# A change to a kernel

A Trainium2 kernel in raw Bass. Each change is traced through the code before it is run; then its result is given, and at the end why.

## The inputs

The reference program's inputs, by name, type and shape:

~~~text
dense_ctx: float32 [512, 16]
ids: int32 [512, 40]
tbl_0: float32 [12500, 32]
tbl_1: float32 [125000, 32]
tbl_2: float32 [1250, 32]
tbl_3: float32 [12500, 32]
tbl_4: float32 [125000, 32]
tbl_5: float32 [1250, 32]
tbl_6: float32 [12500, 32]
tbl_7: float32 [12500, 32]
tbl_8: float32 [12500, 32]
tbl_9: float32 [125000, 32]
tbl_10: float32 [125000, 32]
tbl_11: float32 [12500, 32]
tbl_12: float32 [12500, 32]
tbl_13: float32 [125000, 32]
tbl_14: float32 [1250, 32]
tbl_15: float32 [1250, 32]
tbl_16: float32 [1250, 32]
tbl_17: float32 [12500, 32]
tbl_18: float32 [1000, 32]
tbl_19: float32 [1000, 32]
tbl_20: float32 [1000, 32]
tbl_21: float32 [1000, 32]
tbl_22: float32 [12500, 32]
tbl_23: float32 [1250, 32]
tbl_24: float32 [12500, 32]
tbl_25: float32 [1000, 32]
tbl_26: float32 [1000, 32]
tbl_27: float32 [12500, 32]
tbl_28: float32 [1000, 32]
tbl_29: float32 [1000, 32]
tbl_30: float32 [1250, 32]
tbl_31: float32 [125000, 32]
tbl_32: float32 [12500, 32]
tbl_33: float32 [12500, 32]
tbl_34: float32 [12500, 32]
tbl_35: float32 [1250, 32]
tbl_36: float32 [1000, 32]
tbl_37: float32 [1250, 32]
tbl_38: float32 [1000, 32]
tbl_39: float32 [1000, 32]
W_top1: float32 [796, 512]
b_top1: float32 [512]
W_top2: float32 [512, 256]
b_top2: float32 [256]
W_top3: float32 [256, 1]
L0_rec_bilinear_matrices: float32 [780, 32, 32]
~~~

## The kernel

This version passes the check below.

~~~python
from contextlib import ExitStack
import numpy as np
import concourse.bass as bass
from concourse import mybir
F32 = mybir.dt.float32
F32R = mybir.dt.float32r
I32 = mybir.dt.int32
ALU = mybir.AluOpType
ACT = mybir.ActivationFunctionType
P = 128
H = P // 2
BATCH, FIELDS, DIM = 512, 40, 32
DENSE = 16
HID1, HID2 = 512, 256
BT = BATCH // P
CH = P // DIM
CHUNKS = FIELDS // CH
QUADS = CHUNKS * (CHUNKS + 1) // 2
QZ = DIM // CH
ZC = -(-QUADS // QZ)
NB1, NB2 = HID1 // P, HID2 // P
BLK = 2
PQ = CH * BLK
PIECES = -(-QUADS // PQ)
TCOLS = CH * DIM
QCOLS = CH * TCOLS
FIELD_ORDER = list(range(FIELDS))
GATHER_SLOTS, SPLIT_SLOTS, EMB_SLOTS = 3, 1, 2
PROD_SLOTS = 3
STACK_SLOTS = 2
RAW_SLOTS = 1
PART_SLOTS = 2
STEPS = 1 + CH // 2
LEAD = [0, 0, 0, 0, 0, 0, 0, 0, 1, 4]
assert QUADS % QZ != 0 and (QZ - 1) * CH == DIM - CH
def first_quad(c):
    return c * (c + 1) // 2
def steps_done(c, s):
    return STEPS * c + s + 1
def tiles_of(c, r):
    return min(CH, CH * c + CH - 1 - CH * r)
def walk():
    order = [("turn", 0)]
    for c in range(CHUNKS):
        for r in range(c + 1):
            if c + 1 < CHUNKS and r == c + 1 - LEAD[c + 1]:
                order.append(("turn", c + 1))
            order.append(("quad", c, r))
        if c + 1 < CHUNKS and LEAD[c + 1] == 0:
            order.append(("turn", c + 1))
    return order
def build(nc, ids, tables, m_raw, w1, b1, w2, b2, w3, dense_t, ident, sel_z, sel_dense, out):
    order = walk()
    with ExitStack() as ctx:
        def sb(name, shape, dt=F32):
            return ctx.enter_context(nc.sbuf_tensor(name, shape, dt))
        def sem(name):
            return ctx.enter_context(nc.semaphore(name))
        ids_sb = sb("ids_sb", [P, BT * FIELDS], I32)
        gathered = sb("gathered", [P, GATHER_SLOTS, BT, CH * DIM])
        split = sb("split", [P, SPLIT_SLOTS, BT, CH, 2, DIM], F32R)
        emb_t = sb("emb_t", [P, EMB_SLOTS, BATCH])
        x_stack = sb("x_stack", [P, FIELDS - 1, BATCH], F32R)
        raw = sb("raw", [P, RAW_SLOTS, BLK, QCOLS])
        m_hi = sb("m_hi", [P, PART_SLOTS, BLK, QCOLS], F32R)
        m_lo = sb("m_lo", [P, PART_SLOTS, BLK, QCOLS], F32R)
        m_stack = sb("m_stack", [P, STACK_SLOTS, BLK, CH, QCOLS], F32R)
        prod = sb("prod", [P, PROD_SLOTS, CH, BATCH])
        z_sb = sb("z_sb", [P, ZC, BATCH])
        w1_sb = sb("w1_sb", [P, ZC, HID1])
        w2_sb = sb("w2_sb", [P, NB1, HID2])
        w3_sb = sb("w3_sb", [P, NB2])
        b1_sb = sb("b1_sb", [P, NB1])
        b2_sb = sb("b2_sb", [P, NB2])
        dense_sb = sb("dense_sb", [P, BATCH])
        ident_sb = sb("ident_sb", [P, P])
        ident_r = sb("ident_r", [P, P], F32R)
        sel_z_sb = sb("sel_z_sb", [P, 2 * DIM - CH])
        sel_dense_sb = sb("sel_dense_sb", [P, CH, DIM])
        y_sb = sb("y_sb", [1, BATCH])
        h1_sb = prod[:, (QUADS - 3) % PROD_SLOTS, :, :]
        h2_sb = prod[:, (QUADS - 2) % PROD_SLOTS, 0:NB2, :]
        y_ps = [ctx.enter_context(nc.psum_tensor(f"y_ps{h}", [P, 2, BATCH], F32)) for h in range(2)]
        z_ps = ctx.enter_context(nc.psum_tensor("z_ps", [P, BATCH], F32))
        turn_ps = ctx.enter_context(nc.psum_tensor("turn_ps", [P, BATCH], F32))
        h1a_ps = ctx.enter_context(nc.psum_tensor("h1a_ps", [P, 2, BATCH], F32))
        h1_ps = [h1a_ps[:, 0, :], h1a_ps[:, 1, :], turn_ps[:, :], y_ps[1][:, 1, :]]
        h2_ps = [y_ps[0][:, 0, :], y_ps[0][:, 1, :]]
        ids_landed = sem("ids_landed")
        ident_landed = sem("ident_landed")
        sel_landed = sem("sel_landed")
        w1_landed = sem("w1_landed")
        tail_landed = sem("tail_landed")
        dense_zeroed = sem("dense_zeroed")
        dense_landed = sem("dense_landed")
        rows_landed = [sem(f"rows_landed{c}") for c in range(CHUNKS)]
        raw_landed = [sem(f"raw_landed{s}") for s in range(RAW_SLOTS)]
        stack_landed = [sem(f"stack_landed{s}") for s in range(STACK_SLOTS)]
        ident_rounded = sem("ident_rounded")
        rows_hi = sem("rows_hi")
        rows_lo = sem("rows_lo")
        m_hi_done = sem("m_hi_done")
        m_lo_done = sem("m_lo_done")
        turned = sem("turned")
        copied = sem("copied")
        y_ready = sem("y_ready")
        prod_ready = sem("prod_ready")
        quad_summed = sem("quad_summed")
        z_copied = sem("z_copied")
        h1_ready = sem("h1_ready")
        relu1_act, relu1_dve = sem("relu1_act"), sem("relu1_dve")
        h2_ready = sem("h2_ready")
        relu2_act, relu2_dve = sem("relu2_act"), sem("relu2_dve")
        logit_ready = sem("logit_ready")
        logit_copied = sem("logit_copied")
        out_written = sem("out_written")
        ROWS_INC = 16 * CH * BT
        STACK_INC = 16 * CH * 4
        block = ctx.enter_context(nc.Block())
        @block.sync
        def _(sp):
            def load_raw(k):
                sp.dma_start(raw[:, k % RAW_SLOTS, :, :], m_raw[:, BLK * k:BLK * k + BLK, :]).then_inc(raw_landed[k % RAW_SLOTS], 16)
            sp.dma_start(ids_sb[:, :], ids.rearrange("(t p) f -> p t f", p=P)).then_inc(ids_landed, 16)
            load_raw(0)
            sp.dma_start(ident_sb[:, :], ident).then_inc(ident_landed, 16)
            sp.dma_start(sel_z_sb[:, :], sel_z).then_inc(sel_landed, 16)
            sp.dma_start(sel_dense_sb[:, :, :], sel_dense).then_inc(sel_landed, 16)
            for k in range(PIECES):
                sp.wait_ge(m_lo_done, k + 1)
                if k + RAW_SLOTS < PIECES:
                    load_raw(k + RAW_SLOTS)
                if k >= STACK_SLOTS:
                    sp.wait_ge(y_ready, 2 * PQ * (k - STACK_SLOTS + 1))
                for s in range(CH):
                    src = slice(DIM * s, DIM * s + DIM)
                    for copy in range(4):
                        part = (m_hi, m_hi, m_lo, m_lo)[copy]
                        sp.dma_start(m_stack[DIM * copy:DIM * copy + DIM, k % STACK_SLOTS, :, s, :].bitcast(F32),
                                     part[src, k % PART_SLOTS, :, :].bitcast(F32)
                                     ).then_inc(stack_landed[k % STACK_SLOTS], 16)
                if k == 0:
                    sp.dma_start(w1_sb[:, :, :], w1.rearrange("(c p) n -> p c n", p=P)).then_inc(w1_landed, 16)
                    sp.wait_ge(dense_zeroed, 1)
                    for s in range(CH):
                        sp.dma_start(dense_sb[DIM * s:DIM * s + CH, :], dense_t[s]).then_inc(dense_landed, 16)
                    sp.dma_start(w2_sb[:, :, :], w2.rearrange("(c p) n -> p c n", p=P)).then_inc(tail_landed, 16)
                    sp.dma_start(w3_sb[:, :], w3).then_inc(tail_landed, 16)
                    sp.dma_start(b1_sb[:, :], b1).then_inc(tail_landed, 16)
                    sp.dma_start(b2_sb[:, :], b2).then_inc(tail_landed, 16)
            sp.wait_ge(logit_copied, 1)
            sp.dma_start(out.rearrange("(a b) o -> a (b o)", a=1), y_sb[:, :]).then_inc(out_written, 16)
            sp.wait_ge(out_written, 16)
        @block.gpsimd
        def _(pool):
            pool.memset(dense_sb[:, :], 0.0).then_inc(dense_zeroed, 1)
            pool.wait_ge(ids_landed, 16)
            for c in range(CHUNKS):
                if c >= GATHER_SLOTS:
                    pool.wait_ge(turned, steps_done(c - GATHER_SLOTS, 0))
                    pool.wait_ge(rows_lo, c - GATHER_SLOTS + 1)
                for j in range(CH):
                    f = FIELD_ORDER[CH * c + j]
                    for t in range(BT):
                        pool.indirect_dma_start(
                            out=gathered[:, c % GATHER_SLOTS, t, DIM * j:DIM * j + DIM], out_offset=None,
                            in_=tables[f][:, :],
                            in_offset=bass.IndirectOffsetOnAxis(
                                ap=ids_sb[:, FIELDS * t + f:FIELDS * t + f + 1], axis=0),
                        ).then_inc(rows_landed[c], 16)
        @block.scalar
        def _(act):
            act.wait_ge(ident_landed, 16)
            nc.scalar.copy(ident_r[:, :], ident_sb[:, :]).then_inc(ident_rounded, 1)
            def m_part(k):
                act.wait_ge(raw_landed[k % RAW_SLOTS], 16 * (k // RAW_SLOTS + 1))
                if k >= PART_SLOTS:
                    j = k - PART_SLOTS
                    act.wait_ge(stack_landed[j % STACK_SLOTS], STACK_INC * (j // STACK_SLOTS + 1))
                nc.scalar.copy(m_hi[:, k % PART_SLOTS, :, :], raw[:, k % RAW_SLOTS, :, :]).then_inc(m_hi_done, 1)
            def turn(c):
                act.wait_ge(rows_landed[c], ROWS_INC)
                if c >= SPLIT_SLOTS:
                    act.wait_ge(turned, STEPS * (c - SPLIT_SLOTS + 1))
                nc.scalar.copy(split[:, c % SPLIT_SLOTS, :, :, 0, :],
                               gathered[:, c % GATHER_SLOTS, :, :].rearrange("p t (j d) -> p t j d", d=DIM)
                               ).then_inc(rows_hi, 1)
                act.wait_ge(turned, steps_done(c, 0))
                if c >= EMB_SLOTS:
                    act.wait_ge(prod_ready, 2 * first_quad(c - EMB_SLOTS + 1))
                nc.scalar.copy(emb_t[:, c % EMB_SLOTS, :], turn_ps[:, :]).then_inc(copied, 1)
                for s in range(CH // 2):
                    act.wait_ge(turned, steps_done(c, 1 + s))
                    for j in range(2 * s, min(2 * s + 2, FIELDS - 1 - CH * c)):
                        parts = turn_ps[H * (j % 2):H * (j % 2) + H, :]
                        for copy in range(2):
                            last = nc.scalar.copy(x_stack[H * copy:H * copy + H, CH * c + j, :], parts)
                    last.then_inc(copied, 1)
            for k in range(STACK_SLOTS):
                m_part(k)
            m = 0
            for what in order:
                if what[0] == "turn":
                    turn(what[1])
                    continue
                if m % PQ == PQ - 1 and m // PQ + STACK_SLOTS < PIECES:
                    m_part(m // PQ + STACK_SLOTS)
                if m % QZ == 2 and m > QZ:
                    act.wait_ge(quad_summed, m - 2)
                    nc.scalar.copy(z_sb[:, m // QZ - 1, :], z_ps[:, :]).then_inc(z_copied, 1)
                m += 1
            act.wait_ge(quad_summed, QUADS)
            nc.scalar.copy(z_sb[:, ZC - 1, :], z_ps[:, :]).then_inc(z_copied, 1)
            act.wait_ge(tail_landed, 16 * 4)
            for n in range(0, NB1, 2):
                act.wait_ge(h1_ready, n + 1)
                nc.scalar.activation(h1_sb[:, n, :], h1_ps[n], ACT.Relu, bias=b1_sb[:, n:n + 1]).then_inc(relu1_act, 1)
            act.wait_ge(h2_ready, 1)
            nc.scalar.activation(h2_sb[:, 0, :], h2_ps[0], ACT.Relu, bias=b2_sb[:, 0:1]).then_inc(relu2_act, 1)
            act.wait_ge(logit_ready, 1)
            nc.scalar.copy(y_sb[:, :], z_ps[0:1, :]).then_inc(logit_copied, 1)
        @block.vector
        def _(dve):
            def m_part(k):
                dve.wait_ge(m_hi_done, k + 1)
                nc.vector.tensor_tensor(m_lo[:, k % PART_SLOTS, :, :], raw[:, k % RAW_SLOTS, :, :],
                                        m_hi[:, k % PART_SLOTS, :, :].bitcast(F32), ALU.subtract).then_inc(m_lo_done, 1)
            def turn(c):
                dve.wait_ge(rows_hi, c + 1)
                nc.vector.tensor_tensor(split[:, c % SPLIT_SLOTS, :, :, 1, :],
                                        gathered[:, c % GATHER_SLOTS, :, :].rearrange("p t (j d) -> p t j d", d=DIM),
                                        split[:, c % SPLIT_SLOTS, :, :, 0, :].bitcast(F32),
                                        ALU.subtract).then_inc(rows_lo, 1)
            for k in range(STACK_SLOTS):
                m_part(k)
            m = 0
            for what in order:
                if what[0] == "turn":
                    turn(what[1])
                    continue
                c, r = what[1:]
                if m % PQ == PQ - 1 and m // PQ + STACK_SLOTS < PIECES:
                    m_part(m // PQ + STACK_SLOTS)
                if r == 0:
                    dve.wait_ge(copied, steps_done(c, 0))
                for h in range(2):
                    n = min(2, tiles_of(c, r) - 2 * h)
                    if h == 0 and m >= PROD_SLOTS:
                        dve.wait_ge(quad_summed, m - PROD_SLOTS + 1)
                    dve.wait_ge(y_ready, 2 * m + h + 1)
                    nc.vector.tensor_tensor(prod[:, m % PROD_SLOTS, 2 * h:2 * h + n, :], y_ps[h][:, 0:n, :],
                                            emb_t[:, c % EMB_SLOTS:c % EMB_SLOTS + 1, :].broadcast_to([P, n, BATCH]),
                                            ALU.mult).then_inc(prod_ready, 1)
                m += 1
            dve.wait_ge(tail_landed, 16 * 4)
            for n in range(1, NB1, 2):
                dve.wait_ge(h1_ready, n + 1)
                nc.vector.tensor_scalar(h1_sb[:, n, :], h1_ps[n], b1_sb[:, n:n + 1], 0.0, ALU.add,
                                        ALU.max).then_inc(relu1_dve, 1)
            dve.wait_ge(h2_ready, 2)
            nc.vector.tensor_scalar(h2_sb[:, 1, :], h2_ps[1], b2_sb[:, 1:2], 0.0, ALU.add,
                                    ALU.max).then_inc(relu2_dve, 1)
        @block.tensor
        def _(pe):
            def turn_step(c, s):
                n = steps_done(c, s) - 1
                if n:
                    pe.wait_ge(copied, n)
                if s == 0:
                    pe.wait_ge(rows_landed[c], ROWS_INC)
                if s == 1:
                    pe.wait_ge(rows_lo, c + 1)
                for t in range(BT):
                    cols = turn_ps[:, P * t:P * t + P]
                    if s == 0:
                        mm = nc.tensor.matmul(cols, gathered[:, c % GATHER_SLOTS, t, :], ident_sb[:, :],
                                              start=True, stop=True)
                    else:
                        rows = split[:, c % SPLIT_SLOTS, t, 2 * s - 2:2 * s, :, :].rearrange("p j h d -> p (j h d)")
                        mm = nc.tensor.matmul(cols, rows, ident_r[:, :], start=True, stop=True)
                mm.then_inc(turned, 1)
            def turn(c):
                for s in range(STEPS):
                    turn_step(c, s)
            def bilinear(m, c, r, h):
                k = m // PQ
                if h == 0 and m % PQ == 0:
                    pe.wait_ge(stack_landed[k % STACK_SLOTS], STACK_INC * (k // STACK_SLOTS + 1))
                if h == 0 and r == c:
                    pe.wait_ge(copied, STEPS * (c + 1))
                if m:
                    pe.wait_ge(prod_ready, 2 * (m - 1) + h + 1)
                for t in range(2 * h, min(2 * h + 2, tiles_of(c, r))):
                    mm = nc.tensor.matmul(y_ps[h][:, t - 2 * h, :],
                                          m_stack[:, k % STACK_SLOTS, m % PQ // CH, m % CH, TCOLS * t:TCOLS * t + TCOLS],
                                          x_stack[:, CH * r + t, :], start=True, stop=True)
                mm.then_inc(y_ready, 1)
            def sum_quad(m, tiles):
                k = m % QZ
                if k == 0 and m:
                    pe.wait_ge(z_copied, m // QZ)
                if m == QZ * (ZC - 1):
                    pe.wait_ge(dense_landed, 16 * CH)
                    for q in range(CH):
                        nc.tensor.matmul(z_ps[DIM * q:DIM * q + DIM, :], sel_dense_sb[:, q, :], dense_sb[:, :],
                                         start=True, stop=False)
                pe.wait_ge(prod_ready, 2 * m + 2)
                for t in range(tiles):
                    first = m < QZ * (ZC - 1) and (k == 0 or (m == 1 and t == CH - 1))
                    last = k == QZ - 1 or m == QUADS - 1 or (m == QUADS - 2 and t == CH - 1)
                    mm = nc.tensor.matmul(z_ps[DIM * t:DIM * t + DIM, :],
                                          sel_z_sb[:, CH * (QZ - 1 - k):CH * (QZ - 1 - k) + DIM],
                                          prod[:, m % PROD_SLOTS, t, :], start=first,
                                          stop=last)
                mm.then_inc(quad_summed, 1)
            def hidden1(zc, n):
                pe.wait_ge(z_copied, zc + 1)
                mm = nc.tensor.matmul(h1_ps[n], w1_sb[:, zc, P * n:P * n + P], z_sb[:, zc, :],
                                      start=(zc == 0), stop=(zc == ZC - 1))
                if zc == ZC - 1:
                    mm.then_inc(h1_ready, 1)
            pe.wait_ge(ident_landed, 16)
            pe.wait_ge(ident_rounded, 1)
            last_turn = max(n for n, what in enumerate(order) if what[0] == "turn")
            todo2 = list(range(ZC - 1))
            m = 0
            unsummed = []
            pe.wait_ge(sel_landed, 32)
            for n, what in enumerate(order):
                if what[0] == "turn":
                    turn(what[1])
                    continue
                c, r = what[1:]
                bilinear(m, c, r, 0)
                if len(unsummed) == 2:
                    sum_quad(*unsummed.pop(0))
                bilinear(m, c, r, 1)
                unsummed.append((m, tiles_of(c, r)))
                if m % QZ == 3 and m > QZ:
                    if m // QZ == 1:
                        pe.wait_ge(w1_landed, 16)
                    hidden1(m // QZ - 1, 0)
                    hidden1(m // QZ - 1, 1)
                if n > last_turn and c == CHUNKS - 1 and todo2 and QZ * (todo2[0] + 1) + 2 < m:
                    if todo2[0] == 0:
                        pe.wait_ge(copied, STEPS * CHUNKS)
                    hidden1(todo2.pop(0), 2)
                m += 1
            pe.wait_ge(prod_ready, 2 * (QUADS - 1))
            sum_quad(*unsummed.pop(0))
            for zc in range(2):
                hidden1(zc, 3)
            sum_quad(*unsummed.pop(0))
            for zc in todo2:
                hidden1(zc, 2)
            for zc in range(2, ZC - 1):
                hidden1(zc, 3)
            for n in range(NB1):
                hidden1(ZC - 1, n)
            pe.wait_ge(tail_landed, 16 * 4)
            for k in range(NB1):
                pe.wait_ge((relu1_act, relu1_dve)[k % 2], k // 2 + 1)
                for n in range(NB2):
                    mm = nc.tensor.matmul(h2_ps[n], w2_sb[:, k, P * n:P * n + P], h1_sb[:, k, :],
                                          start=(k == 0), stop=(k == NB1 - 1))
                    if k == NB1 - 1:
                        mm.then_inc(h2_ready, 1)
            for n in range(NB2):
                pe.wait_ge((relu2_act, relu2_dve)[n], 1)
                mm = nc.tensor.matmul(z_ps[0:1, :], w3_sb[:, n:n + 1], h2_sb[:, n, :], start=(n == 0), stop=(n == NB2 - 1))
            mm.then_inc(logit_ready, 1)
def layouts(w_top1, dense_ctx, bilinear):
    pair = {}
    for i in range(FIELDS):
        for j in range(i + 1, FIELDS):
            pair[i, j] = len(pair)
    m_raw = np.zeros((CH, DIM, PIECES * BLK, CH, CH, DIM), bilinear.dtype)
    w1 = np.zeros((ZC * P, w_top1.shape[1]), w_top1.dtype)
    for c in range(CHUNKS):
        for j in range(CH):
            for i in range(CH * c + j):
                m, t = first_quad(c) + i // CH, i % CH
                a, b = FIELD_ORDER[i], FIELD_ORDER[CH * c + j]
                p = pair[min(a, b), max(a, b)]
                m_raw[m % CH, :, m // CH, t, j] = bilinear[p] if a < b else bilinear[p].T
                w1[P * (m // QZ) + DIM * t + CH * (m % QZ) + j] = w_top1[p]
    for f in range(DENSE):
        w1[P * (ZC - 1) + DIM * (f // CH) + DIM - CH + f % CH] = w_top1[len(pair) + f]
    dense_t = np.ascontiguousarray(dense_ctx.T.reshape(CH, CH, BATCH).transpose(1, 0, 2))
    return m_raw.reshape(P, PIECES * BLK, QCOLS), w1, dense_t
def selectors():
    sel_z = np.zeros((P, 2 * DIM - CH), np.float32)
    sel_dense = np.zeros((P, CH, DIM), np.float32)
    for p in range(P):
        sel_z[p, DIM - CH + p // DIM] = 1
    for q in range(CH):
        for s in range(CH):
            sel_dense[DIM * s + q, q, DIM - CH + s] = 1
    return np.eye(P, dtype=np.float32), sel_z, sel_dense
def kernel(**inputs):
    import concourse.bacc as _bacc
    from concourse.bass_utils import run_bass_kernel_spmd as _run
    given = {name: np.asarray(a) for name, a in inputs.items()}
    m_raw, w1, dense_t = layouts(given["W_top1"], given["dense_ctx"], given["L0_rec_bilinear_matrices"])
    ident, sel_z, sel_dense = selectors()
    laid = {"ids": given["ids"]}
    for f in range(FIELDS):
        laid[f"tbl_{f}"] = given[f"tbl_{f}"]
    laid["m_raw"] = m_raw
    laid["w1"] = w1
    laid["b1"] = given["b_top1"].reshape(NB1, P).T
    laid["w2"] = given["W_top2"]
    laid["b2"] = given["b_top2"].reshape(NB2, P).T
    laid["w3"] = given["W_top3"].reshape(NB2, P).T
    laid["dense_t"] = dense_t
    laid["ident"] = ident
    laid["sel_z"] = sel_z
    laid["sel_dense"] = sel_dense
    nc = _bacc.Bacc("TRN2", target_bir_lowering=False, num_devices=1)
    arrays, aps = {}, {}
    for name, a in laid.items():
        a = np.ascontiguousarray(a)
        arrays[f"in_{name}"] = a
        aps[name] = nc.dram_tensor(f"in_{name}", a.shape, mybir.dt.from_np(a.dtype), kind="ExternalInput").ap()
    out = nc.dram_tensor("out_0", (BATCH, 1), F32, kind="ExternalOutput").ap()
    build(nc, aps["ids"], [aps[f"tbl_{f}"] for f in range(FIELDS)], aps["m_raw"], aps["w1"], aps["b1"], aps["w2"],
          aps["b2"], aps["w3"], aps["dense_t"], aps["ident"], aps["sel_z"], aps["sel_dense"], out)
    r = _run(nc, [arrays], core_ids=[0])
    return r.results[0]["out_0"]
~~~

## The check

Each version is built for the chip and then run in the instruction-level simulator with its race detector on. The run must end, and the outputs must be finite and agree with the reference within bounds. A version can fail by a data race, a semaphore race, a deadlock, NaN or inf, wrong values, a read of memory that it has not written, or a refusal by the build. The simulator fills memory that was never written with NaN and refuses most reads of bytes that still belong to an earlier tile.

## Change 1, to the kernel above

~~~diff
--- before.py
+++ after.py
@@ -24,32 +24,55 @@
 PIECES = -(-QUADS // PQ)
 TCOLS = CH * DIM
 QCOLS = CH * TCOLS
-FIELD_ORDER = list(range(FIELDS))
-GATHER_SLOTS, SPLIT_SLOTS, EMB_SLOTS = 3, 1, 2
+SMALL = 1000
+LOOKED = [18, 19, 20, 21, 25, 26, 28, 29]
+FIELD_ORDER = LOOKED + [f for f in range(FIELDS) if f not in LOOKED]
+LC = len(LOOKED) // CH
+KT = -(-SMALL // P)
+ONEHOT_SLOTS = 8
+GATHER_SLOTS, EMB_SLOTS = 3, 2
 PROD_SLOTS = 3
 STACK_SLOTS = 2
 RAW_SLOTS = 1
 PART_SLOTS = 2
 STEPS = 1 + CH // 2
-LEAD = [0, 0, 0, 0, 0, 0, 0, 0, 1, 4]
+LEAD = {c: (0, [0] * STEPS) for c in range(LC, CHUNKS)}
+LEAD[CHUNKS - 2] = (2, [1, 1, 0])
+LEAD[CHUNKS - 1] = (6, [4, 3, 2])
+PARTIAL = 4
 assert QUADS % QZ != 0 and (QZ - 1) * CH == DIM - CH
 def first_quad(c):
     return c * (c + 1) // 2
 def steps_done(c, s):
-    return STEPS * c + s + 1
+    return c + 1 if c < LC else LC + STEPS * (c - LC) + s + 1
 def tiles_of(c, r):
     return min(CH, CH * c + CH - 1 - CH * r)
 def walk():
-    order = [("turn", 0)]
+    order, summed = [], 0
     for c in range(CHUNKS):
         for r in range(c + 1):
-            if c + 1 < CHUNKS and r == c + 1 - LEAD[c + 1]:
-                order.append(("turn", c + 1))
-            order.append(("quad", c, r))
-        if c + 1 < CHUNKS and LEAD[c + 1] == 0:
-            order.append(("turn", c + 1))
+            left = c + 1 - r
+            m = first_quad(c) + r
+            if LC <= c + 1 < CHUNKS:
+                split_at, steps_at = LEAD[c + 1]
+                if left == split_at:
+                    order.append(("split", c + 1))
+                order += [("turn", c + 1, s) for s in range(STEPS) if steps_at[s] == left]
+            order.append(("quad", m, c, r))
+            summed = max(summed, m - 1)
+            if m % PQ == PQ - 1 and m // PQ + STACK_SLOTS < PIECES:
+                order.append(("piece", m // PQ + STACK_SLOTS))
+            if m % QZ == 1 and m > QZ:
+                order.append(("z", m // QZ - 1))
+            if m % QZ == 2 and m > QZ:
+                order += [("hidden", m // QZ - 1, n) for n in range(2)]
+        if LC <= c + 1 < CHUNKS:
+            split_at, steps_at = LEAD[c + 1]
+            if split_at == 0:
+                order += [("flush",), ("split", c + 1)]
+            order += [("turn", c + 1, s) for s in range(STEPS) if steps_at[s] == 0]
     return order
-def build(nc, ids, tables, m_raw, w1, b1, w2, b2, w3, dense_t, ident, sel_z, sel_dense, out):
+def build(nc, ids, ids_rows, small, row_of, tables, m_raw, w1, b1, w2, b2, w3, dense_t, ident, sel_z, sel_dense, sel_emb, out):
     order = walk()
     with ExitStack() as ctx:
         def sb(name, shape, dt=F32):
@@ -58,7 +81,7 @@
             return ctx.enter_context(nc.semaphore(name))
         ids_sb = sb("ids_sb", [P, BT * FIELDS], I32)
         gathered = sb("gathered", [P, GATHER_SLOTS, BT, CH * DIM])
-        split = sb("split", [P, SPLIT_SLOTS, BT, CH, 2, DIM], F32R)
+        split = sb("split", [P, BT, CH, 2, DIM], F32R)
         emb_t = sb("emb_t", [P, EMB_SLOTS, BATCH])
         x_stack = sb("x_stack", [P, FIELDS - 1, BATCH], F32R)
         raw = sb("raw", [P, RAW_SLOTS, BLK, QCOLS])
@@ -77,7 +100,17 @@
         ident_r = sb("ident_r", [P, P], F32R)
         sel_z_sb = sb("sel_z_sb", [P, 2 * DIM - CH])
         sel_dense_sb = sb("sel_dense_sb", [P, CH, DIM])
-        y_sb = sb("y_sb", [1, BATCH])
+        row_of_sb = sb("row_of_sb", [P, KT])
+        sel_emb_sb = sb("sel_emb_sb", [P, 2 * P - DIM])
+        sel_emb_r = sb("sel_emb_r", [P, 2 * P - DIM], F32R)
+        y_sb = emb_t[0:1, CHUNKS % EMB_SLOTS, :]
+        looked_ids = prod[:, :, :, :].rearrange("p a b c -> p (a b c)")[:, 0:len(LOOKED) * BATCH].bitcast(I32)
+        small_sb = z_sb[:, :, :].rearrange("p a b -> p (a b)")[:, 0:len(LOOKED) * KT * DIM].rearrange(
+            "p (f k d) -> p f k d", f=len(LOOKED), k=KT)
+        parts_at, onehot_at = 4 * CH, 6 * CH
+        small_parts = x_stack[:, parts_at:onehot_at, :].rearrange("p a b -> p (a b)").rearrange(
+            "p (f k h d) -> p f k h d", f=len(LOOKED), k=KT, h=2)
+        onehot = x_stack[:, onehot_at:onehot_at + ONEHOT_SLOTS, :]
         h1_sb = prod[:, (QUADS - 3) % PROD_SLOTS, :, :]
         h2_sb = prod[:, (QUADS - 2) % PROD_SLOTS, 0:NB2, :]
         y_ps = [ctx.enter_context(nc.psum_tensor(f"y_ps{h}", [P, 2, BATCH], F32)) for h in range(2)]
@@ -86,6 +119,7 @@
         h1a_ps = ctx.enter_context(nc.psum_tensor("h1a_ps", [P, 2, BATCH], F32))
         h1_ps = [h1a_ps[:, 0, :], h1a_ps[:, 1, :], turn_ps[:, :], y_ps[1][:, 1, :]]
         h2_ps = [y_ps[0][:, 0, :], y_ps[0][:, 1, :]]
+        look_ps = [h1a_ps[:, 0, :], h1a_ps[:, 1, :], z_ps[:, :]]
         ids_landed = sem("ids_landed")
         ident_landed = sem("ident_landed")
         sel_landed = sem("sel_landed")
@@ -96,7 +130,15 @@
         rows_landed = [sem(f"rows_landed{c}") for c in range(CHUNKS)]
         raw_landed = [sem(f"raw_landed{s}") for s in range(RAW_SLOTS)]
         stack_landed = [sem(f"stack_landed{s}") for s in range(STACK_SLOTS)]
-        ident_rounded = sem("ident_rounded")
+        ids_rows_landed = [sem(f"ids_rows_landed{c}") for c in range(LC)]
+        small_landed = sem("small_landed")
+        row_of_landed = sem("row_of_landed")
+        consts_rounded = sem("consts_rounded")
+        small_hi, small_lo = sem("small_hi"), sem("small_lo")
+        onehot_ready = sem("onehot_ready")
+        onehot_used = sem("onehot_used")
+        looked_up = sem("looked_up")
+        looked_copied = sem("looked_copied")
         rows_hi = sem("rows_hi")
         rows_lo = sem("rows_lo")
         m_hi_done = sem("m_hi_done")
@@ -123,7 +165,13 @@
                 sp.dma_start(raw[:, k % RAW_SLOTS, :, :], m_raw[:, BLK * k:BLK * k + BLK, :]).then_inc(raw_landed[k % RAW_SLOTS], 16)
             sp.dma_start(ids_sb[:, :], ids.rearrange("(t p) f -> p t f", p=P)).then_inc(ids_landed, 16)
             load_raw(0)
+            sp.dma_start(row_of_sb[:, :], row_of).then_inc(row_of_landed, 16)
+            sp.dma_start(small_sb, small).then_inc(small_landed, 16)
+            for c in range(LC):
+                sp.dma_start(looked_ids[:, CH * BATCH * c:CH * BATCH * (c + 1)],
+                             ids_rows[c:c + 1, :].broadcast_to([P, CH * BATCH])).then_inc(ids_rows_landed[c], 16)
             sp.dma_start(ident_sb[:, :], ident).then_inc(ident_landed, 16)
+            sp.dma_start(sel_emb_sb[:, :], sel_emb).then_inc(ident_landed, 16)
             sp.dma_start(sel_z_sb[:, :], sel_z).then_inc(sel_landed, 16)
             sp.dma_start(sel_dense_sb[:, :, :], sel_dense).then_inc(sel_landed, 16)
             for k in range(PIECES):
@@ -149,16 +197,16 @@
                     sp.dma_start(b1_sb[:, :], b1).then_inc(tail_landed, 16)
                     sp.dma_start(b2_sb[:, :], b2).then_inc(tail_landed, 16)
             sp.wait_ge(logit_copied, 1)
-            sp.dma_start(out.rearrange("(a b) o -> a (b o)", a=1), y_sb[:, :]).then_inc(out_written, 16)
+            sp.dma_start(out.rearrange("(a b) o -> a (b o)", a=1), y_sb).then_inc(out_written, 16)
             sp.wait_ge(out_written, 16)
         @block.gpsimd
         def _(pool):
             pool.memset(dense_sb[:, :], 0.0).then_inc(dense_zeroed, 1)
             pool.wait_ge(ids_landed, 16)
-            for c in range(CHUNKS):
-                if c >= GATHER_SLOTS:
+            for c in range(LC, CHUNKS):
+                if c - LC >= GATHER_SLOTS:
                     pool.wait_ge(turned, steps_done(c - GATHER_SLOTS, 0))
-                    pool.wait_ge(rows_lo, c - GATHER_SLOTS + 1)
+                    pool.wait_ge(rows_lo, c - LC - GATHER_SLOTS + 1)
                 for j in range(CH):
                     f = FIELD_ORDER[CH * c + j]
                     for t in range(BT):
@@ -170,45 +218,58 @@
                         ).then_inc(rows_landed[c], 16)
         @block.scalar
         def _(act):
-            act.wait_ge(ident_landed, 16)
-            nc.scalar.copy(ident_r[:, :], ident_sb[:, :]).then_inc(ident_rounded, 1)
             def m_part(k):
                 act.wait_ge(raw_landed[k % RAW_SLOTS], 16 * (k // RAW_SLOTS + 1))
                 if k >= PART_SLOTS:
                     j = k - PART_SLOTS
                     act.wait_ge(stack_landed[j % STACK_SLOTS], STACK_INC * (j // STACK_SLOTS + 1))
                 nc.scalar.copy(m_hi[:, k % PART_SLOTS, :, :], raw[:, k % RAW_SLOTS, :, :]).then_inc(m_hi_done, 1)
-            def turn(c):
+            def split_rows(c):
                 act.wait_ge(rows_landed[c], ROWS_INC)
-                if c >= SPLIT_SLOTS:
-                    act.wait_ge(turned, STEPS * (c - SPLIT_SLOTS + 1))
-                nc.scalar.copy(split[:, c % SPLIT_SLOTS, :, :, 0, :],
+                if c > LC:
+                    act.wait_ge(turned, steps_done(c - 1, STEPS - 1))
+                nc.scalar.copy(split[:, :, :, 0, :],
                                gathered[:, c % GATHER_SLOTS, :, :].rearrange("p t (j d) -> p t j d", d=DIM)
                                ).then_inc(rows_hi, 1)
+            def copy_emb(c):
                 act.wait_ge(turned, steps_done(c, 0))
                 if c >= EMB_SLOTS:
                     act.wait_ge(prod_ready, 2 * first_quad(c - EMB_SLOTS + 1))
                 nc.scalar.copy(emb_t[:, c % EMB_SLOTS, :], turn_ps[:, :]).then_inc(copied, 1)
-                for s in range(CH // 2):
-                    act.wait_ge(turned, steps_done(c, 1 + s))
-                    for j in range(2 * s, min(2 * s + 2, FIELDS - 1 - CH * c)):
-                        parts = turn_ps[H * (j % 2):H * (j % 2) + H, :]
-                        for copy in range(2):
-                            last = nc.scalar.copy(x_stack[H * copy:H * copy + H, CH * c + j, :], parts)
+            def copy_stack(i, parts):
+                for copy in range(2):
+                    last = nc.scalar.copy(x_stack[H * copy:H * copy + H, i, :], parts)
+                return last
+            m_part(0)
+            act.wait_ge(small_landed, 16)
+            for f in range(len(LOOKED)):
+                nc.scalar.copy(small_parts[:, f, :, 0, :], small_sb[:, f, :, :]).then_inc(small_hi, 1)
+            act.wait_ge(ident_landed, 32)
+            nc.scalar.copy(ident_r[:, :], ident_sb[:, :]).then_inc(consts_rounded, 1)
+            nc.scalar.copy(sel_emb_r[:, :], sel_emb_sb[:, :]).then_inc(consts_rounded, 1)
+            m_part(1)
+            for c in range(LC):
+                for i in range(CH * c, CH * c + CH):
+                    act.wait_ge(looked_up, i + 1)
+                    copy_stack(i, look_ps[i % len(look_ps)][0:H, :]).then_inc(looked_copied, 1)
+                copy_emb(c)
+            for what, *at in order:
+                if what == "split":
+                    split_rows(*at)
+                elif what == "turn":
+                    c, s = at
+                    if s == 0:
+                        copy_emb(c)
+                        continue
+                    act.wait_ge(turned, steps_done(c, s))
+                    for j in range(2 * s - 2, min(2 * s, FIELDS - 1 - CH * c)):
+                        last = copy_stack(CH * c + j, turn_ps[H * (j % 2):H * (j % 2) + H, :])
                     last.then_inc(copied, 1)
-            for k in range(STACK_SLOTS):
-                m_part(k)
-            m = 0
-            for what in order:
-                if what[0] == "turn":
-                    turn(what[1])
-                    continue
-                if m % PQ == PQ - 1 and m // PQ + STACK_SLOTS < PIECES:
-                    m_part(m // PQ + STACK_SLOTS)
-                if m % QZ == 2 and m > QZ:
-                    act.wait_ge(quad_summed, m - 2)
-                    nc.scalar.copy(z_sb[:, m // QZ - 1, :], z_ps[:, :]).then_inc(z_copied, 1)
-                m += 1
+                elif what == "piece":
+                    m_part(*at)
+                elif what == "z":
+                    act.wait_ge(quad_summed, QZ * (at[0] + 1))
+                    nc.scalar.copy(z_sb[:, at[0], :], z_ps[:, :]).then_inc(z_copied, 1)
             act.wait_ge(quad_summed, QUADS)
             nc.scalar.copy(z_sb[:, ZC - 1, :], z_ps[:, :]).then_inc(z_copied, 1)
             act.wait_ge(tail_landed, 16 * 4)
@@ -218,29 +279,42 @@
             act.wait_ge(h2_ready, 1)
             nc.scalar.activation(h2_sb[:, 0, :], h2_ps[0], ACT.Relu, bias=b2_sb[:, 0:1]).then_inc(relu2_act, 1)
             act.wait_ge(logit_ready, 1)
-            nc.scalar.copy(y_sb[:, :], z_ps[0:1, :]).then_inc(logit_copied, 1)
+            nc.scalar.copy(y_sb, z_ps[0:1, :]).then_inc(logit_copied, 1)
         @block.vector
         def _(dve):
             def m_part(k):
                 dve.wait_ge(m_hi_done, k + 1)
                 nc.vector.tensor_tensor(m_lo[:, k % PART_SLOTS, :, :], raw[:, k % RAW_SLOTS, :, :],
                                         m_hi[:, k % PART_SLOTS, :, :].bitcast(F32), ALU.subtract).then_inc(m_lo_done, 1)
-            def turn(c):
-                dve.wait_ge(rows_hi, c + 1)
-                nc.vector.tensor_tensor(split[:, c % SPLIT_SLOTS, :, :, 1, :],
+            def split_rows(c):
+                dve.wait_ge(rows_hi, c - LC + 1)
+                nc.vector.tensor_tensor(split[:, :, :, 1, :],
                                         gathered[:, c % GATHER_SLOTS, :, :].rearrange("p t (j d) -> p t j d", d=DIM),
-                                        split[:, c % SPLIT_SLOTS, :, :, 0, :].bitcast(F32),
-                                        ALU.subtract).then_inc(rows_lo, 1)
-            for k in range(STACK_SLOTS):
-                m_part(k)
-            m = 0
-            for what in order:
-                if what[0] == "turn":
-                    turn(what[1])
+                                        split[:, :, :, 0, :].bitcast(F32), ALU.subtract).then_inc(rows_lo, 1)
+            m_part(0)
+            dve.wait_ge(row_of_landed, 16)
+            for f in range(len(LOOKED)):
+                dve.wait_ge(small_hi, f + 1)
+                nc.vector.tensor_tensor(small_parts[:, f, :, 1, :], small_sb[:, f, :, :],
+                                        small_parts[:, f, :, 0, :].bitcast(F32), ALU.subtract).then_inc(small_lo, 1)
+                if f % CH == 0:
+                    dve.wait_ge(ids_rows_landed[f // CH], 16)
+                for k in range(KT):
+                    n = KT * f + k
+                    if n >= ONEHOT_SLOTS:
+                        dve.wait_ge(onehot_used, n - ONEHOT_SLOTS + 1)
+                    nc.vector.tensor_scalar(onehot[:, n % ONEHOT_SLOTS, :], looked_ids[:, BATCH * f:BATCH * (f + 1)],
+                                            row_of_sb[:, k:k + 1], None, ALU.is_equal).then_inc(onehot_ready, 1)
+                if f == 0:
+                    m_part(1)
+            for what, *at in order:
+                if what == "split":
+                    split_rows(*at)
+                elif what == "piece":
+                    m_part(*at)
+                if what != "quad":
                     continue
-                c, r = what[1:]
-                if m % PQ == PQ - 1 and m // PQ + STACK_SLOTS < PIECES:
-                    m_part(m // PQ + STACK_SLOTS)
+                m, c, r = at
                 if r == 0:
                     dve.wait_ge(copied, steps_done(c, 0))
                 for h in range(2):
@@ -251,7 +325,6 @@
                     nc.vector.tensor_tensor(prod[:, m % PROD_SLOTS, 2 * h:2 * h + n, :], y_ps[h][:, 0:n, :],
                                             emb_t[:, c % EMB_SLOTS:c % EMB_SLOTS + 1, :].broadcast_to([P, n, BATCH]),
                                             ALU.mult).then_inc(prod_ready, 1)
-                m += 1
             dve.wait_ge(tail_landed, 16 * 4)
             for n in range(1, NB1, 2):
                 dve.wait_ge(h1_ready, n + 1)
@@ -269,25 +342,44 @@
                 if s == 0:
                     pe.wait_ge(rows_landed[c], ROWS_INC)
                 if s == 1:
-                    pe.wait_ge(rows_lo, c + 1)
+                    pe.wait_ge(rows_lo, c - LC + 1)
                 for t in range(BT):
                     cols = turn_ps[:, P * t:P * t + P]
                     if s == 0:
                         mm = nc.tensor.matmul(cols, gathered[:, c % GATHER_SLOTS, t, :], ident_sb[:, :],
                                               start=True, stop=True)
                     else:
-                        rows = split[:, c % SPLIT_SLOTS, t, 2 * s - 2:2 * s, :, :].rearrange("p j h d -> p (j h d)")
+                        rows = split[:, t, 2 * s - 2:2 * s, :, :].rearrange("p j h d -> p (j h d)")
                         mm = nc.tensor.matmul(cols, rows, ident_r[:, :], start=True, stop=True)
                 mm.then_inc(turned, 1)
-            def turn(c):
-                for s in range(STEPS):
-                    turn_step(c, s)
+            def look_up(i):
+                if i >= len(look_ps):
+                    pe.wait_ge(looked_copied, i - len(look_ps) + 1)
+                pe.wait_ge(small_lo, i + 1)
+                for k in range(KT):
+                    n = KT * i + k
+                    pe.wait_ge(onehot_ready, n + 1)
+                    mm = nc.tensor.matmul(look_ps[i % len(look_ps)][0:H, :],
+                                          small_parts[:, i, k, :, :].rearrange("p h d -> p (h d)"),
+                                          onehot[:, n % ONEHOT_SLOTS, :], start=(k == 0), stop=(k == KT - 1))
+                    if k < KT - 1:
+                        mm.then_inc(onehot_used, 1)
+                mm.then_inc(looked_up, 1)
+                nc.tensor.sem_inc(onehot_used, 1)
+            def turn_looked(c):
+                pe.wait_ge(looked_copied, CH * (c + 1))
+                if c:
+                    pe.wait_ge(copied, c)
+                for j in range(CH):
+                    mm = nc.tensor.matmul(turn_ps[:, :], sel_emb_r[:, DIM * (CH - 1 - j):DIM * (CH - 1 - j) + P],
+                                          x_stack[:, CH * c + j, :], start=(j == 0), stop=(j == CH - 1))
+                mm.then_inc(turned, 1)
             def bilinear(m, c, r, h):
                 k = m // PQ
                 if h == 0 and m % PQ == 0:
                     pe.wait_ge(stack_landed[k % STACK_SLOTS], STACK_INC * (k // STACK_SLOTS + 1))
                 if h == 0 and r == c:
-                    pe.wait_ge(copied, STEPS * (c + 1))
+                    pe.wait_ge(copied, steps_done(c, STEPS - 1))
                 if m:
                     pe.wait_ge(prod_ready, 2 * (m - 1) + h + 1)
                 for t in range(2 * h, min(2 * h + 2, tiles_of(c, r))):
@@ -319,33 +411,38 @@
                                       start=(zc == 0), stop=(zc == ZC - 1))
                 if zc == ZC - 1:
                     mm.then_inc(h1_ready, 1)
-            pe.wait_ge(ident_landed, 16)
-            pe.wait_ge(ident_rounded, 1)
+            pe.wait_ge(ident_landed, 32)
+            pe.wait_ge(consts_rounded, 2)
+            for c in range(LC):
+                for i in range(CH * c, CH * c + CH):
+                    look_up(i)
+                turn_looked(c)
             last_turn = max(n for n, what in enumerate(order) if what[0] == "turn")
             todo2 = list(range(ZC - 1))
-            m = 0
             unsummed = []
             pe.wait_ge(sel_landed, 32)
-            for n, what in enumerate(order):
-                if what[0] == "turn":
-                    turn(what[1])
+            for n, (what, *at) in enumerate(order):
+                if what == "turn":
+                    turn_step(*at)
+                elif what == "flush":
+                    while unsummed:
+                        sum_quad(*unsummed.pop(0))
+                elif what == "hidden":
+                    if at == [0, 0]:
+                        pe.wait_ge(w1_landed, 16)
+                    hidden1(*at)
+                if what != "quad":
                     continue
-                c, r = what[1:]
+                m, c, r = at
                 bilinear(m, c, r, 0)
                 if len(unsummed) == 2:
                     sum_quad(*unsummed.pop(0))
                 bilinear(m, c, r, 1)
                 unsummed.append((m, tiles_of(c, r)))
-                if m % QZ == 3 and m > QZ:
-                    if m // QZ == 1:
-                        pe.wait_ge(w1_landed, 16)
-                    hidden1(m // QZ - 1, 0)
-                    hidden1(m // QZ - 1, 1)
                 if n > last_turn and c == CHUNKS - 1 and todo2 and QZ * (todo2[0] + 1) + 2 < m:
                     if todo2[0] == 0:
-                        pe.wait_ge(copied, STEPS * CHUNKS)
+                        pe.wait_ge(copied, steps_done(CHUNKS - 1, STEPS - 1))
                     hidden1(todo2.pop(0), 2)
-                m += 1
             pe.wait_ge(prod_ready, 2 * (QUADS - 1))
             sum_quad(*unsummed.pop(0))
             for zc in range(2):
@@ -388,6 +485,11 @@
         w1[P * (ZC - 1) + DIM * (f // CH) + DIM - CH + f % CH] = w_top1[len(pair) + f]
     dense_t = np.ascontiguousarray(dense_ctx.T.reshape(CH, CH, BATCH).transpose(1, 0, 2))
     return m_raw.reshape(P, PIECES * BLK, QCOLS), w1, dense_t
+def small_tables(tables):
+    small = np.zeros((P * KT, len(tables), DIM), tables[0].dtype)
+    for n, table in enumerate(tables):
+        small[:SMALL, n] = table
+    return small.reshape(P, KT, len(tables), DIM).transpose(0, 2, 1, 3)
 def selectors():
     sel_z = np.zeros((P, 2 * DIM - CH), np.float32)
     sel_dense = np.zeros((P, CH, DIM), np.float32)
@@ -396,15 +498,20 @@
     for q in range(CH):
         for s in range(CH):
             sel_dense[DIM * s + q, q, DIM - CH + s] = 1
-    return np.eye(P, dtype=np.float32), sel_z, sel_dense
+    sel_emb = np.zeros((P, 2 * P - DIM), np.float32)
+    for p in range(H):
+        sel_emb[p, P - DIM + p % DIM] = 1
+    row_of = np.arange(P * KT, dtype=np.float32).reshape(P, KT)
+    return np.eye(P, dtype=np.float32), sel_z, sel_dense, sel_emb, row_of
 def kernel(**inputs):
     import concourse.bacc as _bacc
     from concourse.bass_utils import run_bass_kernel_spmd as _run
     given = {name: np.asarray(a) for name, a in inputs.items()}
     m_raw, w1, dense_t = layouts(given["W_top1"], given["dense_ctx"], given["L0_rec_bilinear_matrices"])
-    ident, sel_z, sel_dense = selectors()
-    laid = {"ids": given["ids"]}
-    for f in range(FIELDS):
+    ident, sel_z, sel_dense, sel_emb, row_of = selectors()
+    laid = {"ids": given["ids"], "ids_rows": given["ids"].T[LOOKED].reshape(LC, CH * BATCH)}
+    laid["small"] = small_tables([given[f"tbl_{f}"] for f in LOOKED])
+    for f in FIELD_ORDER[len(LOOKED):]:
         laid[f"tbl_{f}"] = given[f"tbl_{f}"]
     laid["m_raw"] = m_raw
     laid["w1"] = w1
@@ -416,6 +523,8 @@
     laid["ident"] = ident
     laid["sel_z"] = sel_z
     laid["sel_dense"] = sel_dense
+    laid["sel_emb"] = sel_emb
+    laid["row_of"] = row_of
     nc = _bacc.Bacc("TRN2", target_bir_lowering=False, num_devices=1)
     arrays, aps = {}, {}
     for name, a in laid.items():
@@ -423,7 +532,8 @@
         arrays[f"in_{name}"] = a
         aps[name] = nc.dram_tensor(f"in_{name}", a.shape, mybir.dt.from_np(a.dtype), kind="ExternalInput").ap()
     out = nc.dram_tensor("out_0", (BATCH, 1), F32, kind="ExternalOutput").ap()
-    build(nc, aps["ids"], [aps[f"tbl_{f}"] for f in range(FIELDS)], aps["m_raw"], aps["w1"], aps["b1"], aps["w2"],
-          aps["b2"], aps["w3"], aps["dense_t"], aps["ident"], aps["sel_z"], aps["sel_dense"], out)
+    build(nc, aps["ids"], aps["ids_rows"], aps["small"], aps["row_of"],
+          {f: aps[f"tbl_{f}"] for f in FIELD_ORDER[len(LOOKED):]}, aps["m_raw"], aps["w1"], aps["b1"], aps["w2"],
+          aps["b2"], aps["w3"], aps["dense_t"], aps["ident"], aps["sel_z"], aps["sel_dense"], aps["sel_emb"], out)
     r = _run(nc, [arrays], core_ids=[0])
     return r.results[0]["out_0"]
~~~

### Trace

1. Diff, hunk by hunk.
- Constants: `LOOKED` (8 fields) moves to the front of `FIELD_ORDER`; LC=2, KT=8, ONEHOT_SLOTS=8; `steps_done` gives one step per looked chunk.
- `walk` now also emits split, turn step, flush, piece, z and hidden entries.
- Buffers: `split` loses its slot axis. `row_of_sb`, `sel_emb_sb`, `sel_emb_r` are new. `y_sb` lies in `emb_t`, `looked_ids` in `prod`, `small_sb` in `z_sb`, `small_parts` and `onehot` in `x_stack`, `look_ps` in the h1a banks and `z_ps`.
- Queues: SP gains loads; Pool gathers from chunk 2; ACT rounds tables and copies lookups; DVE builds one-hots; PE gains `look_up` and `turn_looked`.
- Host: `small_tables`, `sel_emb`, `row_of`, `ids_rows`.

2. Do the aliases fit? `prod` has 3*4*512=6144 words and `looked_ids` needs 8*512=4096. `z_sb` has 7*512=3584 and `small_sb` needs 8*8*32=2048. `small_parts` needs 8*8*2*32=4096, which is x_stack rows 16..23. `onehot` takes rows 24..31 of 39. All fit. SBUF changes by 32+896+896-2048 bytes, so it shrinks.

3. Are the aliased bytes free when reused? Chunks 0..3 write x_stack rows 0..15 only; chunk 4 writes row 16 after a `turned` value that PE raises behind every lookup. DVE itself reads `looked_ids` and then writes `prod`. `z_sb[0]` is written after `quad_summed` 8, which needs DVE products issued after DVE's last `small_sb` read. `y_sb` replaces emb slot 0 (last used by chunk 8) after `logit_ready`. These are ordered by semaphore chains.

4. Are lookup values right? `row_of[p,k]=8p+k`, and `small.reshape(P, KT, ...)` places row 8p+k at the same point; padding rows are zero. `ids.T[LOOKED]` gives 512 columns per field, matching `BATCH*f`. A lookup has M=(h d)=64, hi in rows 0..31 and lo in 32..63. `copy_stack` writes both halves of x_stack, as the hi, hi, lo, lo copies of `m_stack` expect. In `turn_looked`, the selector one at column 96+p%32, in a window starting at 32(3-j), lands at 32j+p%32; the largest end is 96+128=224, the exact width. Rows 64..127 of the selector are zero and x_stack there is written. The sum hi+lo is the embedding. `layouts` transposes the matrix when a>b, so the permuted field order is consistent.

5. Counts for `turned` and `copied`: chunks 0 and 1 give 1 and 2; chunk 2 gives 3, 4, 5. `turn_step(2,0)` waits `copied` 2. `turn_looked(1)` waits `copied` 1. Chunk 9 ends at 2+21+3=26. Pool chunk 5 waits `steps_done(2,0)`=3 and `rows_lo` 1, the reader of slot 2. These agree.

6. Can a flush deadlock against a z copy? Flushes follow quads 2, 5, 9, 14, 20, 27. A flush that sums a quad with k=0 needs `z_copied`. Only quad 8, at the flush after quad 9, qualifies, and ("z", 0) precedes that flush for ACT; its wait of 8 is met by `sum_quad(7)` during quad 9. In the middle, z for quad 17 waits 16, and quad 15 is summed during quad 17. The last z, at quad 49, waits 48, and quad 47 is summed there. No cycle.

7. Late turns: split(8) stands before quad (7,6), steps 0 and 1 before (7,7), step 2 after. split(9) stands before (8,3) and waits for step 2 of chunk 8, already issued. Copy into emb slot 1 for chunk 9 waits `prod_ready` 2*36, met by chunk 7's products. Pieces: `m_part(2)` after quad 7 needs raw load 2, issued after `m_lo_done` 2. DVE's `m_part(1)` after f=0 needs `m_hi_done` 2, which ACT reaches without waiting on PE. No cycle.

8. PSUM: PE writes `look_ps[i%3]` and waits `looked_copied` i-2, so ACT reads another bank. `turn_looked(1)` waits `looked_copied` 8 before `z_ps` or h1a are used again; each group starts with `start=True`. `turn_ps` is guarded by `copied`. Closed.

9. One-hot slots. DVE: `dve.wait_ge(onehot_used, n - ONEHOT_SLOTS + 1)`, then it writes slot n%8. PE for i=0: matmuls k=0..6 carry `then_inc(onehot_used, 1)`; k=7 carries `looked_up`; then `nc.tensor.sem_inc(onehot_used, 1)`. DVE n=8 needs 1, n=15 needs 8; for i=7, n=63 needs 56. The totals agree, 8 per lookup, so nothing hangs. Does the eighth increment certify that matmul 7 has finished reading slot 7?

10. The Trainium skill's PSUM page classes semaphore operations as sequencer instructions, which wait only for earlier instructions to be dispatched, not completed; it calls a trailing increment no completion signal. PE dispatches matmul 7 once `onehot_ready` reaches 8, so `sem_inc` may land while matmuls 0..7 are still queued. No wait on `looked_up` lies between.

11. Consequence: the value 1 that DVE's n=8 waits for can come from matmul 0 or from this standalone increment, and 8 from matmul 7's neighbours without matmul 7 itself being done. The increments on `onehot_used` have two sources whose order no line fixes. The following effect is a DVE write over slot 7 while matmul 7 reads it. The semaphore ambiguity exists before any overwritten byte does. If the checker lets a PE `sem_inc` follow PE completions in order, the same lines are sound; the printed code does not settle that.

12. Remaining operands: `tensor_scalar` with an int32 input, an fp32 [P,1] scalar and `is_equal` is exact below 2^24, and the ids that match are below 1024. GpSimd touches no PSUM. DMA sources and destinations stay in SBUF and DRAM.

13. Weighing: layout, counts, aliases and banks close. The one open access is the refill of `onehot` under `onehot_used`, whose eighth increment is detached from the matmul. The forecast is a semaphore race at that increment, with the data race on slot 7 behind it; a pass remains possible if program order on the tensor queue is taken as completion order.

Verdict before the run: it fails with a semaphore race (chance of passing: 46 in 100).

### Result

The version failed with a semaphore race.

~~~text
SemaphoreRace: DVE (I-833) waits for semaphore $128 onehot_used >= 1, which can be met by PE (I-1278) (incremented it to 1) and also by PE (I-1293) (incremented it to 8): on hardware the wait may pass after either.
~~~

## Trying a fix

Steps 10 and 11 found it: for DVE I-833's `onehot_used` >= 1, PE I-1278 is matmul 0's increment to 1, and PE I-1293 the standalone `sem_inc` to 8. Slot 7's release must come from its matmul's completion, already counted by `looked_up`.

~~~diff
--- before.py
+++ after.py
@@ -303,5 +303,9 @@
                     n = KT * f + k
                     if n >= ONEHOT_SLOTS:
-                        dve.wait_ge(onehot_used, n - ONEHOT_SLOTS + 1)
+                        i, j = divmod(n - ONEHOT_SLOTS, KT)
+                        if j == KT - 1:
+                            dve.wait_ge(looked_up, i + 1)
+                        else:
+                            dve.wait_ge(onehot_used, (KT - 1) * i + j + 1)
                     nc.vector.tensor_scalar(onehot[:, n % ONEHOT_SLOTS, :], looked_ids[:, BATCH * f:BATCH * (f + 1)],
                                             row_of_sb[:, k:k + 1], None, ALU.is_equal).then_inc(onehot_ready, 1)
@@ -366,5 +370,4 @@
                         mm.then_inc(onehot_used, 1)
                 mm.then_inc(looked_up, 1)
-                nc.tensor.sem_inc(onehot_used, 1)
             def turn_looked(c):
                 pe.wait_ge(looked_copied, CH * (c + 1))
~~~

Every increment now rides on a matmul, so later ones follow the counted ones. Seven `onehot_used` increments per lookup make n=8 wait for 1, n=14 for 7 and n=16 for 8; n=15 waits for `looked_up` 1, raised by matmul 7. Lookup 0 needs only slots filled without a wait, so no cycle starts there. The remaining risk is a second fault in the aliases or the reordered quads; their chains close on paper. Chance of passing: 83 in 100.

The patched version passed the check.

The pass bears out the cause: each wait for a slot now rests on the matmul that read it. The patched version was not run on a chip. The patch cures the fault and gives up no part of the change; slot 7's refill now waits for matmul 7's completion, where its dispatch could let the refill go. "needs only slots filled without a wait" is false: DVE waits there for `small_hi`, `row_of_landed` and `ids_rows_landed`, none raised by PE.

## Why change 1 failed

The deciding rule is the Trainium skill's PSUM page: a sequencer instruction waits only for earlier ones to be dispatched. An increment that a wait did not count, and that can stand in for one it counted, is safe only behind that wait or behind the increments it counted; the standalone one was behind neither. By that page a chip can be harmed too, with wrong one-hot data. Before the change these slots did not exist, and every PE increment rode on a matmul.

The trace in hindsight. Steps 9 to 11 decided it and hold: they counted eight increments per lookup, found the eighth detached from its matmul, and named the two rivals for the value 1 that the message then names.

Step 11 follows the damage only to slot 7; the reported wait guards n=8, which writes slot 0. The patched version has neither exposure.

The doubt in steps 11 and 13, whether the checker lets `sem_inc` follow PE completions in order, was left to a guess; the result settles that it does not.

To carry over. When a semaphore releases a buffer slot after a matmul, check that each increment sits on the matmul that reads the slot, on a later matmul, on a drain behind it, or on an instruction whose engine has waited for that completion; a standalone `sem_inc` behind it, with neither a wait for that completion nor an explicit drain in between, marks dispatch, not completion, and can stand in for the increment of a matmul still in flight.
